# Rescheduling the hand-over from the output-projection tiles to the first gate/up unit: operand combinations, weight sums and the tile-6 transpose

A Trainium2 kernel in raw Bass for eight cores, reviewed for correctness before it was run.

## The reference

~~~python
import numpy as np
import jax
import jax.numpy as jnp
def _softmax(x, axis=-1):
    return jax.nn.softmax(x, axis=axis)
def _gelu(x):
    return jax.nn.gelu(x, approximate=True)
def _silu(x):
    return jax.nn.silu(x)
def _sigmoid(x):
    return jax.nn.sigmoid(x)
def _layernorm(x, axis=-1, eps=1e-5):
    m = jnp.mean(x, axis=axis, keepdims=True)
    v = jnp.var(x, axis=axis, keepdims=True)
    return (x - m) / jnp.sqrt(v + eps)
def _scatter_add(tgt, idx, src, axis=0):
    return tgt.at[idx].add(src)
def _segment_sum(src, seg, n):
    return jax.ops.segment_sum(src, seg, n)
kernel_name = 'mk_seq_preln_d1_jaxref_2048_12f9f8'
def setup_inputs(seed: int = 0):
    np.random.seed(seed)
    _w = jnp.asarray
    def _L0_attn_setup():
        import jax, jax.numpy as jnp
        import numpy as np
        D_MODEL = 2048
        NUM_HEADS = 32
        NUM_KV_HEADS = 8
        HEAD_DIM = D_MODEL // NUM_HEADS
        KV_DIM = NUM_KV_HEADS * HEAD_DIM
        key = jax.random.key(seed)
        ks = jax.random.split(key, 9)
        s = 1.0 / np.sqrt(D_MODEL)
        x = jax.random.normal(ks[0], (4, 1024, D_MODEL), dtype=jnp.float32)
        Wq = jax.random.uniform(ks[1], (D_MODEL, D_MODEL), jnp.float32, -s, s)
        bq = jax.random.uniform(ks[2], (D_MODEL,), jnp.float32, -s, s)
        Wk = jax.random.uniform(ks[3], (D_MODEL, KV_DIM), jnp.float32, -s, s)
        bk = jax.random.uniform(ks[4], (KV_DIM,), jnp.float32, -s, s)
        Wv = jax.random.uniform(ks[5], (D_MODEL, KV_DIM), jnp.float32, -s, s)
        bv = jax.random.uniform(ks[6], (KV_DIM,), jnp.float32, -s, s)
        Wo = jax.random.uniform(ks[7], (D_MODEL, D_MODEL), jnp.float32, -s, s)
        bo = jax.random.uniform(ks[8], (D_MODEL,), jnp.float32, -s, s)
        return {'x': x, 'Wq': Wq, 'bq': bq, 'Wk': Wk, 'bk': bk, 'Wv': Wv, 'bv': bv, 'Wo': Wo, 'bo': bo}
    _L0_attn_in = _L0_attn_setup()
    def _L0_ffn_setup():
        import jax, jax.numpy as jnp
        import numpy as np
        ZERO_POINT = 128.0
        def _dequant(wq, scale):
            return (wq.astype(jnp.float32) - ZERO_POINT) * scale[:, None]
        key = jax.random.key(seed)
        ks = jax.random.split(key, 7)
        H, I = (2048, 8192)
        B, S = (2, 2048)
        hidden_state = jax.random.normal(ks[0], (B, S, H), dtype=jnp.float32)
        gate_w = jax.random.randint(ks[1], (I, H), 0, 256, dtype=jnp.int32)
        up_w = jax.random.randint(ks[2], (I, H), 0, 256, dtype=jnp.int32)
        down_w = jax.random.randint(ks[3], (H, I), 0, 256, dtype=jnp.int32)
        gate_scale = jax.random.uniform(ks[4], (I,), dtype=jnp.float32) * 0.02
        up_scale = jax.random.uniform(ks[5], (I,), dtype=jnp.float32) * 0.02
        down_scale = jax.random.uniform(ks[6], (H,), dtype=jnp.float32) * 0.02
        return {'hidden_state': hidden_state, 'gate_w': gate_w, 'gate_scale': gate_scale, 'up_w': up_w, 'up_scale': up_scale, 'down_w': down_w, 'down_scale': down_scale}
    _L0_ffn_in = _L0_ffn_setup()
    _d = {
        "L0_attn_x": _L0_attn_in["x"],
        "L0_attn_Wq": _L0_attn_in["Wq"],
        "L0_attn_bq": _L0_attn_in["bq"],
        "L0_attn_Wk": _L0_attn_in["Wk"],
        "L0_attn_bk": _L0_attn_in["bk"],
        "L0_attn_Wv": _L0_attn_in["Wv"],
        "L0_attn_bv": _L0_attn_in["bv"],
        "L0_attn_Wo": _L0_attn_in["Wo"],
        "L0_attn_bo": _L0_attn_in["bo"],
        "L0_ffn_gate_w": _L0_ffn_in["gate_w"],
        "L0_ffn_gate_scale": _L0_ffn_in["gate_scale"],
        "L0_ffn_up_w": _L0_ffn_in["up_w"],
        "L0_ffn_up_scale": _L0_ffn_in["up_scale"],
        "L0_ffn_down_w": _L0_ffn_in["down_w"],
        "L0_ffn_down_scale": _L0_ffn_in["down_scale"],
    }
    _x0 = _d["L0_attn_x"]
    _d["L0_attn_x"] = jax.random.normal(jax.random.fold_in(jax.random.key(seed), 1), (4, 2048, 2048), dtype=_x0.dtype)
    del _x0
    return _d
def reference(L0_attn_x, L0_attn_Wq, L0_attn_bq, L0_attn_Wk, L0_attn_bk, L0_attn_Wv, L0_attn_bv, L0_attn_Wo, L0_attn_bo, L0_ffn_gate_w, L0_ffn_gate_scale, L0_ffn_up_w, L0_ffn_up_scale, L0_ffn_down_w, L0_ffn_down_scale):
    def _L0_attn_ref(x, Wq, bq, Wk, bk, Wv, bv, Wo, bo):
        import jax, jax.numpy as jnp
        import numpy as np
        D_MODEL = 2048
        NUM_HEADS = 32
        NUM_KV_HEADS = 8
        HEAD_DIM = D_MODEL // NUM_HEADS
        KV_DIM = NUM_KV_HEADS * HEAD_DIM
        B, S, _ = x.shape
        g = NUM_HEADS // NUM_KV_HEADS
        q = (x @ Wq + bq).reshape(B, S, NUM_HEADS, HEAD_DIM).transpose(0, 2, 1, 3)
        k = (x @ Wk + bk).reshape(B, S, NUM_KV_HEADS, HEAD_DIM).transpose(0, 2, 1, 3)
        v = (x @ Wv + bv).reshape(B, S, NUM_KV_HEADS, HEAD_DIM).transpose(0, 2, 1, 3)
        k = jnp.repeat(k, g, axis=1)
        v = jnp.repeat(v, g, axis=1)
        scores = jnp.einsum('bhqd,bhkd->bhqk', q, k) / np.sqrt(HEAD_DIM)
        attn = jax.nn.softmax(scores, axis=-1)
        ctx = jnp.einsum('bhqk,bhkd->bhqd', attn, v)
        ctx = ctx.transpose(0, 2, 1, 3).reshape(B, S, D_MODEL)
        return ctx @ Wo + bo
    def _L0_ffn_ref(hidden_state, gate_w, gate_scale, up_w, up_scale, down_w, down_scale):
        import jax, jax.numpy as jnp
        import numpy as np
        ZERO_POINT = 128.0
        def _dequant(wq, scale):
            return (wq.astype(jnp.float32) - ZERO_POINT) * scale[:, None]
        Wg = _dequant(gate_w, gate_scale)
        Wu = _dequant(up_w, up_scale)
        Wd = _dequant(down_w, down_scale)
        g = jnp.einsum('bsh,ih->bsi', hidden_state, Wg)
        u = jnp.einsum('bsh,ih->bsi', hidden_state, Wu)
        h = jax.nn.silu(g) * u
        return jnp.einsum('bsi,hi->bsh', h, Wd)
    x = L0_attn_x
    x = x + _L0_attn_ref(_layernorm(x, axis=-1), L0_attn_Wq, L0_attn_bq, L0_attn_Wk, L0_attn_bk, L0_attn_Wv, L0_attn_bv, L0_attn_Wo, L0_attn_bo)
    x = x + _L0_ffn_ref(_layernorm(x, axis=-1), L0_ffn_gate_w, L0_ffn_gate_scale, L0_ffn_up_w, L0_ffn_up_scale, L0_ffn_down_w, L0_ffn_down_scale)
    return x
~~~

## The kernel before

This version passed the check below.

Parts that the change does not touch are left out, as marked.

~~~python
import numpy as np
import ml_dtypes
import concourse.bass as bass
import concourse.mybir as mybir
from concourse.bass_utils import run_bass_kernel_spmd
from contextlib import ExitStack
F32 = mybir.dt.float32
BF16 = mybir.dt.bfloat16
I32 = mybir.dt.int32
U8 = mybir.dt.uint8
AF = mybir.ActivationFunctionType
ALU = mybir.AluOpType
AX = mybir.AxisListType
P = 128
D = 2048
S = 2048
TOK = 1024
KVD = 512
NH, NKV, HD = 32, 8, 64
II = 8192
EPS = 1e-5
KB = 1024
ARENA_BYTES = 203 * KB
# ... lines 24 to 31 left out
def build_program():
    nc = bass.Bass("TRN2", target_bir_lowering=False)
    xt = nc.dram_tensor("xt", [S, D], F32, kind="ExternalInput")
    wq = nc.dram_tensor("wq", [16, P, D], F32, kind="ExternalInput")
    wk = nc.dram_tensor("wk", [P, II], F32, kind="ExternalInput")
    wv = nc.dram_tensor("wv", [P, II], F32, kind="ExternalInput")
    wo = nc.dram_tensor("wo", [4, P, II], F32, kind="ExternalInput")
    bq2 = nc.dram_tensor("bq2", [P, 16], F32, kind="ExternalInput")
    bk2 = nc.dram_tensor("bk2", [P, 4], F32, kind="ExternalInput")
    bvb = nc.dram_tensor("bvb", [P, KVD], F32, kind="ExternalInput")
    bob = nc.dram_tensor("bob", [P, D], F32, kind="ExternalInput")
    gwt = nc.dram_tensor("gwt", [32, P, 4096], I32, kind="ExternalInput")
    uwt = nc.dram_tensor("uwt", [32, P, 4096], I32, kind="ExternalInput")
    dwt = nc.dram_tensor("dwt", [4, 8, P, 4096], I32, kind="ExternalInput")
    gs2 = nc.dram_tensor("gs2", [P, 64], F32, kind="ExternalInput")
    us2 = nc.dram_tensor("us2", [P, 64], F32, kind="ExternalInput")
    dsb_d = nc.dram_tensor("dsb", [P, D], F32, kind="ExternalInput")
    ident_d = nc.dram_tensor("ident", [P, P], BF16, kind="ExternalInput")
    out_d = nc.dram_tensor("out", [TOK, D], F32, kind="ExternalOutput")
    x2d = nc.dram_tensor("x2d", [TOK, D], F32, kind="Internal")
    hmd = nc.dram_tensor("hmd", [12, P, D], BF16, kind="Internal")
    with ExitStack() as ctx:
        def sbuf(name, shape, dtype):
            return ctx.enter_context(nc.sbuf_tensor(name, shape, dtype))
        def psum(name, shape, dtype):
            return ctx.enter_context(nc.psum_tensor(name, shape, dtype))
# ... lines 58 to 73 left out
        PS_A = psum("PS_A", [P, 1024], F32)
        PS_B = psum("PS_B", [P, 1024], F32)
        PS_C = psum("PS_C", [P, 1024], F32)
        PS_D = psum("PS_D", [P, 1024], F32)
        PS_TR = PS_D.bitcast(BF16)
        SEM = {}
        for _s in (["XDC", "XDI", "BOB", "WK", "WV"]
# ... lines 81 to 90 left out
            SEM[_s] = ctx.enter_context(nc.semaphore(_s))
        PE = SEM["PE"]
        ACT = SEM["ACT"]
        DVE = SEM["DVE"]
        GP = SEM["GP"]
        EL = {"t": [], "v": [], "s": [], "y": [], "g": []}
        C = dict(pe=0, act=0, dve=0, gp=0)
        DC = {k: 0 for k in SEM}
# ... lines 99 to 173 left out
        HT_KB = {0: 82, 1: 0, 2: 66, 3: 130}
# ... lines 175 to 184 left out
        WK = bfv(98 * KB, II)
        WV = bfv(114 * KB, II)
        def WQ(i):
            return bfv((130 + 4 * (i % 4)) * KB, D)
        XT_KB = [146, 154, 170, 178]
# ... lines 190 to 199 left out
        REC = f32v(178 * KB, 1024)
        BOB = f32v(182 * KB, D)
# ... lines 202 to 210 left out
        ORDER = [8, 9, 10, 11, 12, 13, 14, 15, 0, 1, 2, 3, 4, 5, 6, 7]
# ... lines 212 to 305 left out
        QLOC = [0, 2, 1, 3]
# ... lines 307 to 382 left out
        XSCHED = {4: [0], 5: [1, 2], 6: [3], 7: [4, 5]}
# ... lines 384 to 420 left out
        def divide(u):
# ... lines 422 to 426 left out
            for hh in range(2):
                cs = slice(hh * 512, hh * 512 + 512)
                r = v_op("reciprocal", REC[0:64, cs], CTU(u)[64:128, cs], inc=True)
            for hh, h in enumerate(_heads_of_pair(pj)):
                cs = slice(hh * 512, hh * 512 + 512)
                b = (h % 2) * 64
                if hh == 0:
# ... lines 434 to 475 left out
        WO_KB = {0: 98, 1: 114, 2: 98, 3: 114}
# ... lines 477 to 541 left out
                    ld_xc(w)
        for _ in fill:
            raise AssertionError
        def blk(kb, cols=512):
            return bfv(kb * KB, cols)
        SEQ = [0, 1, 4, 2, 5, 3, 6, 7]
        XR_KB = {0: 16, 1: 24, 4: 32, 2: 40, 5: 170, 3: 16, 6: 24, 7: 16}
        XR_PREV = {3: 0, 6: 1, 7: 3}
        def XR(tm):
            return f32v(XR_KB[tm] * KB, D)
        def HB2(tm):
            return bfv((198, 146)[SEQ.index(tm) % 2] * KB, D)
        XS_KB = {4: 32, 3: 40, 6: 48, 7: 56, 1: 150}
        def XS(j):
            return bfv(XS_KB[j] * KB, 4096)
        RAW_KB = [190, 98, 106, 114]
        def RAW(i):
            return bfv(RAW_KB[i % 4] * KB, 4096)
        SUM_KB = [158, 122]
        SUM_IDX = {5: 0, 1: 1, 2: 2, 7: 3, 6: 4}
        def SUM(i, j):
            return bfv((SUM_KB[i % 2] + 2 * SUM_IDX[j]) * KB, 1024)
        def WT(s):
            return f32v((132 + 4 * s) * KB, 512)
        def VT(s):
            return f32v((134 + 4 * s) * KB, 512)
        GS_IDX = {11: 0, 12: 1, 21: 2, 22: 3}
        def GSL(j):
            return bfv((140 + GS_IDX[j]) * KB, 512)
        PSALL = [PS_A, PS_B, PS_C, PS_D]
        def BK(i):
            return PSALL[i // 2][:, (i % 2) * 512:(i % 2) * 512 + 512]
        H2_KB = {(0, 0): 66, (1, 0): 74, (0, 1): 82, (1, 1): 90}
        def B_(hh, th):
            return bfv(H2_KB[(hh, th)] * KB, 4096).rearrange("p (c n) -> p c n", c=8)
        def xsv(j):
            return XS(j).rearrange("p (c n) -> p c n", c=8)
        hm_free = ([0 + 4 * i for i in range(8)] + [170 + 4 * i for i in range(5)])
        hm_home = {}
        for p_ in range(12):
            hm_home[p_] = [hm_free[p_] + b for b in range(4)]
        later = ([kb + b for kb in hm_free for b in range(4)]
                 + list(range(144, 150)) + [64, 65] + list(range(198, 203))
                 + list(range(74, 90)))
        late_first = later[48:] + later[:48]
        for p_ in range(12, 32):
            hm_home[p_] = late_first[4 * (p_ - 12):4 * (p_ - 12) + 4]
        reload_kb = [32 + 4 * i for i in range(8)] + [150 + 4 * i for i in range(4)]
        def HM(p, isub, th):
            return blk(hm_home[p][isub * 2 + th])
        raw_dma, pe_m, act_cen, dve_sum = {}, {}, {}, {}
        def load_raw(i):
            if i < 64:
                src = (gwt if i % 2 == 0 else uwt)[i // 2, :, :]
            else:
                src = dwt[(i - 64) // 8, DGRP[(i - 64) % 8], :, :]
            raw_dma[i] = ("RW%d" % (i % 4), g_dma("RW%d" % (i % 4), RAW(i), src))
        DGRP = [3, 4, 5, 6, 7, 0, 1, 2]
        def center(i, q):
            if q == 0:
                s_wait(*raw_dma[i])
            v = RAW(i)[:, q * 1024:(q + 1) * 1024]
            act_cen[i] = s_act(v, v, AF.Copy, bias=-128.0, inc=True)
        SUMS = {5: (0, 1, "add"), 1: (0, 3, "add"), 2: (2, 3, "add"),
                7: (1, 3, "subtract"), 6: (2, 0, "subtract")}
        def wsum(i, j):
            qa, qb, op = SUMS[j]
            v_wait(ACT, act_cen[i])
            v_wait(PE, pe_m.get((i - 2, j), 0))
            r = RAW(i)
            dve_sum[(i, j)] = v_op(
                "tensor_tensor", SUM(i, j), r[:, qa * 1024:(qa + 1) * 1024],
                r[:, qb * 1024:(qb + 1) * 1024], ALU_OF[op], inc=True)
        ALU_OF = {"add": ALU.add, "subtract": ALU.subtract}
        xd_xr, pe_wo, dve_x2, gp_xr, xd_x2o = {}, {}, {}, {}, {}
        pe_t2, act_t2, dve_xs = {}, {}, {}
        PS3 = [PS_A, PS_B, PS_C]
        WO2 = [bfv(kb * KB, II) for kb in (0, 130, 98, 114)]
        XRS = {16: 0, 24: 1, 32: 2, 40: 3, 170: 4}
        def n2(tm):
            return 16 + tm
        def ld_xr(tm):
            s = XRS[XR_KB[tm]]
            if tm == 0:
                y_wait(PE, pe_s[447])
            if tm == 1:
                y_wait(PE, pe_s[511])
            if tm in (4, 2):
                y_wait(PE, pe_x[511])
            if tm == 5:
                y_wait(DVE, dve_nm[31])
            if tm in XR_PREV:
                y_wait(DVE, dve_n[n2(XR_PREV[tm])])
            if tm < 4:
                y_wait("X2C%d" % tm, xd_x2c[12 + tm])
                src = x2d
            else:
                src = xt
            xd_xr[tm] = ("XR%d" % s, y_dma("XR%d" % s, XR(tm),
                                           src[tm * P:(tm + 1) * P, :]))
            if tm >= 4:
                g_wait(*xd_xr[tm])
                gp_xr[tm] = g_op("tensor_tensor", XR(tm), XR(tm), BOB, ALU.add)
        def wo_mm(tm, h, dcs):
            for dc in dcs:
                if tm == 4 and h == 0:
                    t_wait(DVE, dve_nm[31 if dc in (13, 15) else 30])
                for n in range(2):
                    mm(PS3[(2 * (tm - 4) + h) % 3][:, n * 512:n * 512 + 512],
                       CTXT(1, dc)[:, (tm - 4) * P:(tm - 3) * P],
                       WO2[2 * h + n][:, dc * 512:(dc + 1) * 512],
                       start=(dc == 0), stop=(dc == 15), inc=(dc == 15 and n == 1))
            pe_wo[(tm, h)] = C['pe']
        DC4 = [d for d in range(16) if d not in (13, 15)]
        def wo_tile(tm):
            if tm == 4:
                t_wait(ACT, act_e[511])
                t_wait(*wd_wo[4])
                t_wait(*wd_wo[5])
                wo_mm(4, 0, DC4)
                t_wait(*wd_wo[3])
                wo_mm(4, 1, DC4)
                wo_mm(4, 0, (13, 15))
                wo_mm(4, 1, (13, 15))
                return
            for h in range(2):
                idx = 2 * (tm - 4) + h
                t_wait(DVE, dve_ct[31] if idx == 2 else
                       dve_x2[(4 + (idx - 3) // 2, (idx - 3) % 2)])
                wo_mm(tm, h, range(16))
        def x2_tile(tm):
            for h in range(2):
                ps = PS3[(2 * (tm - 4) + h) % 3]
                v_wait(PE, pe_wo[(tm, h)])
                v_wait(GP, gp_xr[tm])
                sl = slice(h * 1024, h * 1024 + 1024)
                dve_x2[(tm, h)] = v_op("tensor_tensor", XR(tm)[:, sl], ps[:],
                                       XR(tm)[:, sl], ALU.add, inc=True)
                v_wait(DVE, dve_x2[(tm, h)])
                for c in (2 * h, 2 * h + 1):
                    bn = v_op("bn_stats", bns[tm][:, c * 6:(c + 1) * 6],
                              XR(tm)[:, c * 512:(c + 1) * 512], inc=True)
            y_wait(DVE, dve_x2[(tm, 1)])
            s = XRS[XR_KB[tm]]
            xd_x2o[tm] = y_dma("X2O%d" % s, x2d[tm * P:(tm + 1) * P, :], XR(tm))
            return bn
        def aggr2(tm, bn):
            v_wait(DVE, bn)
            dve_mv[n2(tm)] = v_op("bn_aggr", mv[tm][:, 0:2], bns[tm][:], inc=True)
            rstd(n2(tm))
        def norm2(tm):
            i = SEQ.index(tm)
            if tm < 4:
                v_wait(*xd_xr[tm])
            if i >= 2:
                v_wait(PE, pe_t2[(SEQ[i - 2], 1)])
            normalise(n2(tm), HB2(tm), XR(tm))
        def tr2(tm):
            i = SEQ.index(tm)
            t_wait(DVE, dve_n[n2(tm)])
            for h in range(2):
                if i:
                    t_wait(ACT, act_t2[(SEQ[i - 1], h)])
                else:
                    t_wait(DVE, max(fill_free.values()))
                for c in range(8):
                    c8 = h * 8 + c
                    t_trans(PS_TR[:, h * 1024 + c * P:h * 1024 + (c + 1) * P],
                            HB2(tm)[:, c8 * P:(c8 + 1) * P], inc=(c == 7))
                pe_t2[(tm, h)] = C['pe']
                s_wait(PE, pe_t2[(tm, h)])
                act_t2[(tm, h)] = s_act(
                    B_(h, tm // 4)[:, :, (tm % 4) * P:(tm % 4 + 1) * P],
                    PS_TR[:, h * 1024:(h + 1) * 1024]
                    .rearrange("p (c n) -> p c n", c=8), AF.Copy, inc=True)
        def xs_cols(tm):
            c = slice((tm - 4) * P, (tm - 3) * P)
            v_wait(ACT, act_t2[(tm, 1)] if tm < 7 else ev7["s"])
            for j, x, y, op in ((1, B_(0, 0), B_(1, 1), ALU.add),
                                (3, B_(0, 1), B_(1, 1), ALU.subtract),
                                (7, B_(1, 0), B_(1, 1), ALU.add),
                                (6, B_(0, 0), B_(0, 1), ALU.add)):
                dve_xs[j] = v_op("tensor_tensor", xsv(j)[:, :, c],
                                 x[:, :, c], y[:, :, c], op, inc=True)
        def tile7():
            for c in range(4):
                ps = PS3[(6 + c // 2) % 3][:, (c % 2) * 512:(c % 2) * 512 + 512]
                if c % 2 == 0:
                    t_wait(DVE, dve_x2[(5, 1) if c == 0 else (6, 0)])
                for dc in range(16):
                    mm(ps, CTXT(1, dc)[:, 384:512],
                       WO2[c][:, dc * 512:(dc + 1) * 512],
                       start=(dc == 0), stop=(dc == 15), inc=(dc == 15))
                v_wait(PE, C['pe'])
                v_wait(GP, gp_xr[7])
                v = XR(7)[:, c * 512:(c + 1) * 512]
                x2 = v_op("tensor_tensor", v, ps, v, ALU.add, inc=True)
                v_wait(DVE, x2)
                bn = v_op("bn_stats", bns[7][:, c * 6:(c + 1) * 6], v, inc=True)
                if c == 1:
                    fill_gap()
            pe_wo[(7, 1)] = C['pe']
            dve_x2[(7, 1)] = x2
            aggr2(7, bn)
            y_wait(DVE, x2)
            s_ = XRS[XR_KB[7]]
            xd_x2o[7] = y_dma("X2O%d" % s_, x2d[7 * P:8 * P, :], XR(7))
        def fill_gap():
            xs_cols(5)
            v_wait(ACT, act_t2[(3, 1)])
            dve_xs[4] = v_op("tensor_tensor", xsv(4), B_(1, 0), B_(0, 0),
                             ALU.subtract, inc=True)
        def norm7():
            v_wait(ACT, act_r[n2(7)])
            v_wait(PE, pe_t2[(6 - 1, 1)])
            n = {}
            for h in (1, 0):
                sl = slice(h * 1024, h * 1024 + 1024)
                n[h] = v_op("tensor_scalar", HB2(7)[:, sl], XR(7)[:, sl],
                            mv[7][:, 0:1], mv[7][:, 3:4], ALU.subtract, ALU.mult,
                            inc=True)
            for h in (1, 0):
                t_wait(DVE, n[h])
                t_wait(ACT, act_t2[(6, h)])
                for c in range(8):
                    c8 = h * 8 + c
                    t_trans(PS_TR[:, h * 1024 + c * P:h * 1024 + (c + 1) * P],
                            HB2(7)[:, c8 * P:(c8 + 1) * P], inc=(c == 7))
                pe_t2[(7, h)] = C['pe']
                dst = B_(h, 1)[:, :, 384:512]
                src = PS_TR[:, h * 1024:(h + 1) * 1024] \
                    .rearrange("p (c n) -> p c n", c=8)
                if h == 1:
                    v_wait(PE, pe_t2[(7, h)])
                    ev7["v"] = v_op("tensor_copy", dst, src, inc=True)
                else:
                    s_wait(PE, pe_t2[(7, h)])
                    ev7["s"] = s_act(dst, src, AF.Copy, inc=True)
        ev7 = {}
        for tm in (0, 1, 4, 2, 5):
            ld_xr(tm)
        for tm in range(4):
            aggr2(tm, dve_bn[12 + tm])
        norm2(0)
        ld_xr(3)
        norm2(1)
        ld_xr(6)
        wo_tile(4)
        tr2(0)
        tr2(1)
        for i in range(4):
            g_wait("X2C%d" % i, xd_x2c[12 + i])
        g_wait(PE, pe_wo[(4, 1)])
        load_raw(0)
        aggr2(4, x2_tile(4))
        norm2(2)
        norm2(4)
        wo_tile(5)
        tr2(4)
        tr2(2)
        aggr2(5, x2_tile(5))
        norm2(3)
        ld_xr(7)
        norm2(5)
        xs_cols(4)
        wo_tile(6)
        tr2(5)
        tr2(3)
        aggr2(6, x2_tile(6))
        norm2(6)
        for q in range(4):
            center(0, q)
        tile7()
        tr2(6)
        g_wait(PE, pe_wo[(7, 1)])
        for i in range(1, 4):
            load_raw(i)
        t_wait(ACT, act_cen[0])
        t_wait(DVE, max(dve_xs[4], dve_x2[(6, 1)]))
        B11 = [blk(66 + c) for c in range(8)]
        B22 = [blk(90 + c) for c in range(8)]
        def xop(j):
            if j == 2:
                return B11
            if j == 5:
                return B22
            return [XS(j)[:, c * 512:(c + 1) * 512] for c in range(8)]
        def wop(u, j):
            if j == 3:
                src = RAW(u)[:, 0:1024]
            elif j == 4:
                src = RAW(u)[:, 3072:4096]
            else:
                src = SUM(u, j)
            return [src[:, c * P:(c + 1) * P] for c in range(8)]
        xops = {j: xop(j) for j in range(1, 8)}
        act_s5, act_g, dve_w, dve_v, dve_v2 = {}, {}, {}, {}, {}
        dve_t11, dve_t22, dve_hm = {}, {}, {}
        xd_hsp, xd_hrl = {}, {}
        def product(u, j, bank, first, last):
            w = wop(u, j)
            for c in range(8):
                mm(BK(bank), w[c], xops[j][c], start=(first and c == 0),
                   stop=(c == 7), inc=(c == 7), skip=not first)
            pe_m[(u, j)] = C['pe']
        def gu_unit(u):
            p, up = divmod(u, 2)
            ba, bd, be = 3 * up, 3 * up + 1, 3 * up + 2
            W, V = WT(up), VT(up)
            def sums(j):
                if u + 1 < 64:
                    wsum(u + 1, j)
            def cen(q):
                center(u + 2, q)
            def hmid(pos, isub, th, src, ready):
                v_wait(ACT, act_g[(p, pos)])
                if pos == 12 and p == 0:
                    for tm in (4, 5, 6, 7):
                        v_wait("X2O%d" % XRS[XR_KB[tm]], xd_x2o[tm])
                    v_wait(GP, gp_xr[7])
                if pos == 12 and p in hm_war:
                    v_wait("HSP", hm_war[p])
                dve_hm[(p, pos)] = v_op(
                    "scalar_tensor_tensor", HM(p, isub, th), src,
                    us2b[:, 2 * p + isub:2 * p + isub + 1], GSL(pos),
                    ALU.mult, ALU.mult, inc=True)
            def gate(pos, isub, src):
                if p > 0:
                    s_wait(DVE, dve_hm[(p - 1, pos)])
                act_g[(p, pos)] = s_act(
                    GSL(pos), src, AF.Silu,
                    scale=gs2b[:, 2 * p + isub:2 * p + isub + 1], inc=True)
            if u == 0:
                product(0, 4, bd, True, False)
                norm7()
                xs_cols(6)
                v_wait(DVE, ev7["v"])
                xs_cols(7)
                for j in (5, 1, 2, 7, 6):
                    wsum(0, j)
                t_wait(DVE, ev7["v"])
            t_wait(DVE, max(dve_sum[(u, 5)], dve_t22.get(u - 2, 0)))
            product(u, 5, be, True, False)
            s_wait(PE, pe_m[(u, 5)])
            if u >= 2:
                if up:
                    s_wait(DVE, dve_hm[(p - 1, 11)])
                else:
                    s_wait(DVE, dve_t11[u - 2])
            act_s5[u] = s_act(W, BK(be), AF.Copy, inc=True)
            if u == 0:
                for q in range(4):
                    center(1, q)
            t_wait(ACT, act_cen[u])
            t_wait(DVE, dve_v2.get(u - 2, 0))
            if u:
                product(u, 4, bd, True, False)
            v_wait(ACT, act_s5[u])
            v_wait(PE, pe_m[(u, 4)])
            dve_w[u] = v_op("tensor_tensor", W, BK(bd), W, ALU.subtract, inc=True)
            sums(5)
            cen(0)
            cen(1)
            t_wait(DVE, max(dve_sum[(u, 1)], dve_t11.get(u - 2, 0), dve_xs[1]))
            product(u, 1, ba, True, False)
            v_wait(PE, pe_m[(u, 1)])
            v_wait(DVE, dve_w[u])
            if u >= 2 and not up:
                v_wait(ACT, act_g[(p - 1, 22)])
            dve_v[u] = v_op("tensor_tensor", V, BK(ba), W, ALU.add, inc=True)
            sums(1)
            t_wait(ACT, act_s5[u])
            product(u, 3, be, False, False)
            if up:
                v_wait(PE, pe_m[(u, 3)])
                hmid(12, 0, 1, BK(be), None)
            else:
                s_wait(PE, pe_m[(u, 3)])
                gate(12, 0, BK(be))
            sums(2)
            cen(2)
            t_wait(DVE, max(dve_w[u], dve_sum[(u, 2)]))
            product(u, 2, bd, False, True)
            if up:
                v_wait(PE, pe_m[(u, 2)])
                hmid(21, 1, 0, BK(bd), None)
            else:
                s_wait(PE, pe_m[(u, 2)])
                gate(21, 1, BK(bd))
                v_wait(ACT, act_g[(p, 21)])
            v_wait(DVE, dve_v[u])
            dve_v2[u] = v_op("tensor_tensor", V, V, BK(bd), ALU.subtract, inc=True)
            sums(7)
            cen(3)
            t_wait(DVE, max(dve_v[u], dve_sum[(u, 7)]))
            product(u, 7, ba, False, True)
            v_wait(PE, pe_m[(u, 7)])
            dve_t11[u] = v_op("tensor_tensor", W, BK(ba), W, ALU.add, inc=True)
            sums(6)
            if up:
                v_wait(DVE, dve_t11[u])
                hmid(11, 0, 0, W, None)
            else:
                s_wait(DVE, dve_t11[u])
                gate(11, 0, W)
            t_wait(DVE, dve_sum[(u, 6)])
            if up:
                t_wait(DVE, dve_hm[(p, 12)])
            else:
                t_wait(ACT, act_g[(p, 12)])
            product(u, 6, be, False, True)
            v_wait(PE, pe_m[(u, 6)])
            v_wait(DVE, dve_v2[u])
            dve_t22[u] = v_op("tensor_tensor", V, V, BK(be), ALU.add, inc=True)
            if up:
                v_wait(DVE, dve_t22[u])
                hmid(22, 1, 1, V, None)
            else:
                s_wait(DVE, dve_t22[u])
                gate(22, 1, V)
            if u + 4 < 96:
                g_wait(PE, pe_m[(u, 3)])
                g_wait(DVE, dve_sum[(u, 6)])
                load_raw(u + 4)
            if up and p < 12:
                y_wait(DVE, dve_hm[(p, 22)])
                y_wait(DVE, dve_hm[(p, 11)])
                xd_hsp[p] = y_dma("HSP", hmd[p, :, :], blk(hm_home[p][0], 2048))
        hm_war = {}
        for p in range(32):
            if p == 12:
                for p_ in range(12, 32):
                    hm_war[p_] = xd_hsp[11]
            gu_unit(2 * p)
            gu_unit(2 * p + 1)
        DSBv = f32v(122 * KB, D)
        y_wait(PE, pe_m[(63, 6)])
        xd_dsb = y_dma("DSB", DSBv, dsb_d[:])
        y_wait("HSP", xd_hsp[11])
        for p in range(12):
            xd_hrl[p // 4] = y_dma("HRL%d" % (p // 4), blk(reload_kb[p], 2048),
                                   hmd[p, :, :])
            hm_home[p] = [reload_kb[p] + b for b in range(4)]
        def X2P(tm):
            return f32v(((66 if tm < 4 else 82) + 2 * tm) * KB, 512)
        def TD(i):
            return f32v((132 + 2 * (i % 2)) * KB, 512)
        xd_xp, xd_op, dve_ev, pe_dn = {}, {}, {}, {}
        def ld_x2(q, tm):
            if q == 0:
                if tm == 0:
                    y_wait(PE, pe_m[(63, 2)])
            else:
                y_wait("OP%d" % tm, xd_op[(q - 1, tm)])
            xd_xp[(q, tm)] = y_dma(
                "XP%d" % tm, X2P(tm),
                x2d[tm * P:(tm + 1) * P, q * 512:(q + 1) * 512])
        for tm in range(8):
            ld_x2(0, tm)
        for c in range(32):
            q, cc = divmod(c, 8)
            grp = DGRP[cc]
            i = 64 + c
            t_wait(ACT, act_cen[i])
            if q == 0 and cc >= 5:
                t_wait("HRL%d" % (cc - 5), xd_hrl[cc - 5])
            if q == 0 and cc < 5:
                t_wait(DVE, dve_hm[(4 * grp + 3, 22)])
            for tm in range(8):
                if cc == 0:
                    if q == 0:
                        t_wait(DVE, dve_t22[62 if tm < 3 else 63])
                    else:
                        t_wait(DVE, dve_ev[(q - 1, tm)])
                for k in range(8):
                    pr, isub = 4 * grp + k // 2, k % 2
                    mm(BK(tm), HM(pr, isub, tm // 4)[:, (tm % 4) * P:
                                                     (tm % 4 + 1) * P],
                       RAW(i)[:, k * 512:(k + 1) * 512],
                       start=(cc == 0 and k == 0), stop=(cc == 7 and k == 7),
                       inc=(k == 7))
                if cc == 7:
                    v_wait(PE, C['pe'])
                    if q == 0 and tm == 0:
                        v_wait("DSB", xd_dsb)
                    n = 8 * q + tm
                    v_op("tensor_tensor", TD(n), BK(tm),
                         DSBv[:, q * 512:(q + 1) * 512], ALU.mult, inc=True)
                    v_wait("XP%d" % tm, xd_xp[(q, tm)])
                    v = X2P(tm)
                    dve_ev[(q, tm)] = v_op(
                        "tensor_tensor", v, v, TD(n), ALU.add,
                        inc=True, chain=True)
                    y_wait(DVE, dve_ev[(q, tm)])
                    xd_op[(q, tm)] = y_dma(
                        "OP%d" % tm,
                        out_d[tm * P:(tm + 1) * P, q * 512:(q + 1) * 512], v)
            pe_dn[c] = C['pe']
            if c + 4 < 32:
                g_wait(PE, pe_dn[c])
                load_raw(i + 4)
            if c + 2 < 32:
                for k in range(4):
                    center(i + 2, k)
            if cc == 7 and q < 3:
                for tm in range(8):
                    ld_x2(q + 1, tm)
        for tm in range(8):
            y_wait("OP%d" % tm, xd_op[(3, tm)])
        return _finish(nc, EL)
def _finish(nc, EL):
    with nc.Block() as block:
        @block.tensor
        def _(eng):
            for f in EL["t"]:
                f(eng)
        @block.vector
        def _(eng):
            for f in EL["v"]:
                f(eng)
        @block.scalar
        def _(eng):
            for f in EL["s"]:
                f(eng)
        @block.sync
        def _(eng):
            for f in EL["y"]:
                f(eng)
        @block.gpsimd
        def _(eng):
            for f in EL["g"]:
                f(eng)
    return nc
_cache = {}
def _get_program():
    if "p" not in _cache:
        _cache["p"] = build_program()
    return _cache["p"]
def make_in_maps(inputs):
# ... lines 1081 to 1137 left out
~~~

## The change

The change shortens the stretch between the last output-projection tiles and the first gate/up product. `XS(4)` is built one 128-column slice at a time as each normalised tile is transposed, instead of in one large subtract. `xs_cols(5)`, `xs_cols(6)`, `tr2(6)` and the first two weight sums of unit 0 move earlier, so that VectorE and TensorE work inside `tile7`. Unit 0 then has only tile 7's columns and three weight sums left to prepare.

~~~diff
--- before.py
+++ after.py
@@ -738,19 +738,25 @@
                 x2 = v_op("tensor_tensor", v, ps, v, ALU.add, inc=True)
                 v_wait(DVE, x2)
                 bn = v_op("bn_stats", bns[7][:, c * 6:(c + 1) * 6], v, inc=True)
                 if c == 1:
-                    fill_gap()
+                    xs4_cols(3)
+                    wsum(0, 5)
+                    tr2(6)
+                if c == 2:
+                    xs_cols(6)
             pe_wo[(7, 1)] = C['pe']
             dve_x2[(7, 1)] = x2
             aggr2(7, bn)
+            wsum(0, 1)
             y_wait(DVE, x2)
             s_ = XRS[XR_KB[7]]
             xd_x2o[7] = y_dma("X2O%d" % s_, x2d[7 * P:8 * P, :], XR(7))
-        def fill_gap():
-            xs_cols(5)
-            v_wait(ACT, act_t2[(3, 1)])
-            dve_xs[4] = v_op("tensor_tensor", xsv(4), B_(1, 0), B_(0, 0),
+        def xs4_cols(tm):
+            c = slice(tm * P, (tm + 1) * P)
+            v_wait(ACT, act_t2[(tm, 1)])
+            dve_xs[4] = v_op("tensor_tensor", xsv(4)[:, :, c],
+                             B_(1, 0)[:, :, c], B_(0, 0)[:, :, c],
                              ALU.subtract, inc=True)
         def norm7():
             v_wait(ACT, act_r[n2(7)])
             v_wait(PE, pe_t2[(6 - 1, 1)])
@@ -795,25 +801,28 @@
         load_raw(0)
         aggr2(4, x2_tile(4))
         norm2(2)
         norm2(4)
+        xs4_cols(0)
+        xs4_cols(1)
         wo_tile(5)
         tr2(4)
         tr2(2)
         aggr2(5, x2_tile(5))
         norm2(3)
         ld_xr(7)
         norm2(5)
         xs_cols(4)
+        xs4_cols(2)
         wo_tile(6)
         tr2(5)
         tr2(3)
         aggr2(6, x2_tile(6))
+        xs_cols(5)
         norm2(6)
         for q in range(4):
             center(0, q)
         tile7()
-        tr2(6)
         g_wait(PE, pe_wo[(7, 1)])
         for i in range(1, 4):
             load_raw(i)
         t_wait(ACT, act_cen[0])
@@ -873,12 +882,11 @@
                     scale=gs2b[:, 2 * p + isub:2 * p + isub + 1], inc=True)
             if u == 0:
                 product(0, 4, bd, True, False)
                 norm7()
-                xs_cols(6)
                 v_wait(DVE, ev7["v"])
                 xs_cols(7)
-                for j in (5, 1, 2, 7, 6):
+                for j in (2, 7, 6):
                     wsum(0, j)
                 t_wait(DVE, ev7["v"])
             t_wait(DVE, max(dve_sum[(u, 5)], dve_t22.get(u - 2, 0)))
             product(u, 5, be, True, False)
~~~

## The check

The check is the build for the chip, then a run in the instruction-level simulator with its race detector on. The run must end, and the outputs must be finite and agree with the reference within bounds. The ways it can end:

A. it passes
B. a data race: two accesses to the same memory (SBUF, PSUM or DRAM) that nothing orders, a PSUM bank conflict among them
C. a semaphore race: a wait that different increments can meet, or an increment or clear that is not ordered with a wait and can change what the wait sees
D. deadlock or hang: instructions wait on each other for ever, whether the build finds the cycle, the simulator stops, or the run times out
E. NaN or inf turns up in an output or on the way
F. wrong values: finite, but they differ from the reference by more than the check allows
G. a read of memory that was never written or still holds another tile's data, or an access out of bounds
H. the build refuses the kernel: no space, an operand or instruction that the hardware rules do not allow, or a check of the builder such as low-precision accumulation
I. the chip stops the program with an error

## The review, before the run

The kernel synchronises by hand, so each moved operation must keep the orderings that its old position gave to its neighbours.

**1. `XS(3)` into `product(0, 3)` (least trusted).** In unit 0, VectorE runs `norm7()`, then `xs_cols(7)`, which writes columns 384:512 of `XS` in the order 1, 3, 7, 6.

- Before, `wsum(0, 5)` and `wsum(0, 1)` followed all four writes. The TensorE waits on `dve_sum[(0, 5)]` and `dve_sum[(0, 1)]` therefore covered every `XS` write.
- Now both sums are issued in or at the end of `tile7`, ahead of `norm7()`.
- `t_wait(DVE, max(dve_sum[(u, 1)], dve_t11.get(u - 2, 0), dve_xs[1]))` therefore resolves to `dve_xs[1]`, the first of the four operations. The `XS(3)` write has the next count.
- `product(u, 3, be, False, False)` reads all 512 columns of each `XS(3)` chunk after only `t_wait(ACT, act_s5[u])`.
- `act_s5[0]` waits on `pe_m[(0, 5)]`. That product's VectorE wait is now `ev7["v"]`, which precedes `xs_cols(7)`.

No path runs from the VectorE write of `XS(3)` to the TensorE read. `product(0, 1)` probably gives enough time for the value to be right, but time is not an ordering.

**2. `XS(4)` over `XR(4)`.** `XR_KB[4]` and `XS_KB[4]` are both 32, and each view is 8 KB.

- `x2_tile(4)` starts `y_dma("X2O%d" % s, x2d[...], XR(tm))`, which reads that area.
- The new `xs4_cols(0)` and `xs4_cols(1)` follow `norm2(4)` and wait only on `act_t2[(0, 1)]` and `act_t2[(1, 1)]`.
- The first visible VectorE wait on that store is in `hmid`, at `pos == 12 and p == 0`, much later.
- The old full write sat after `v_wait(GP, gp_xr[7])`. That wait follows a later load on the same sync queue, an indirect ordering if the queue is taken as in order. The new position lacks even that.
- The 1 MB store can still be reading while VectorE overwrites 256-byte runs. Those bytes would reach `x2d` and then the output. The Trainium skill, "DMA: Bandwidth & Descriptors", says only the full completion count shows that a transfer is done.

**3. `SUM(0, 5)` at 158–160 KB during `tile7`.** TensorE still reads `CTXT(1, dc)` for `c` = 2 and 3 at that point, and `wsum` has no wait covering those reads. The address of `CTXT` is in the omitted lines, so this stays open.

**Checked and found safe**

- `product(0, 4)`: it writes `BK(1)`, the second half of `PS_A`. `dve_xs[4]` now comes from `xs4_cols(3)`, still after the `c == 1` read of that bank.
- `product(0, 5)`: it writes `BK(2)` in `PS_B`. The early `dve_sum[(0, 5)]` no longer covers the `c == 2` read, but the retained `t_wait(DVE, ev7["v"])` does. That wait also covers `B22`.
- `product(0, 2)`: it waits on `dve_w[0]`, after all of `xs_cols(7)`. Products 7 and 6 come later still.
- `tr2(6)` inside `tile7`: `dve_n[n2(6)]` and `act_t2[(3, h)]` are both produced earlier, and PS_D is separate from tile 7's PS_A and PS_B.
- Deadlock: VectorE's `act_cen[0]` wait depends on `load_raw(0)`, released by `pe_wo[(4, 1)]`. `xs_cols(6)` waits on tile-6 copies whose transposes precede the `c == 2` matmuls. No cycle.
- Counts: `v_wait(PE, C['pe'])` at `c == 2` includes the increments of `tr2(6)`, which were issued earlier on the same engine.
- `HB2(7)`: reuse of 146 KB is covered by the `act_t2[(3, 1)]` wait in `xs4_cols(3)`.
- Arithmetic: the four `xs4_cols` slices cover 0:512 exactly once, with the same operands and subtraction. The remaining wsum list `(2, 7, 6)` completes the five.
- Shapes and dtypes are unchanged, and every dictionary key is filled before use.

Two unordered pairs follow from visible lines. Final values may well be right for the first, so the race detector is the likely reporter.

Chances: A 9%, B 81%, C 1%, D 2%, E 1%, F 4%, G 1%, H 1%, I 0%.

Forecast: B.

## The result

The version failed with a data race.

~~~text
RaceCondition: Single-core race (core 0)
WRITE(arena) without proper synchronization with prior op READ(arena) which is DVE instruction #400, but this WRITE is only synchronized with DVE instructions through #398.
Prior Instruction I-12351 : DVE TensorScalarPtr out=[dt.bfloat16@arena_set+101376:[[103936, 128], [1, 2048]]] in=[dt.float32@arena_set+8192:[[51968, 128], [1, 2048]], dt.float32@mv4_set:[[4, 128], [1, 1]], dt.float32@mv4_set+3:[[4, 128], [1, 1]]] op0=AluOpType.subtract reverse0=False op1=AluOpType.mult reverse1=False apply_transpose=False is_tensor_scalar_addr=False is_scalar_tensor_tensor=False is_tensor_tensor_scan=False negate_second_output=False  update:S[DVE]++1
Current Instruction I-12353 : DVE TensorTensor out=[dt.bfloat16@arena_set+16384:[[103936, 128], [512, 8], [1, 128]]] in=[dt.bfloat16@arena_set+37888:[[103936, 128], [512, 8], [1, 128]], dt.bfloat16@arena_set+33792:[[103936, 128], [512, 8], [1, 128]]] op=AluOpType.subtract  update:S[DVE]++1
~~~

## The repair

A later version passed the same check. Against the failing version:

~~~diff
--- before.py
+++ after.py
@@ -539,19 +539,19 @@
             if n == 16 * 16:
                 y_wait(PE, pe_0)
                 for w in range(4):
                     ld_xc(w)
         for _ in fill:
             raise AssertionError
         def blk(kb, cols=512):
             return bfv(kb * KB, cols)
         SEQ = [0, 1, 4, 2, 5, 3, 6, 7]
-        XR_KB = {0: 16, 1: 24, 4: 32, 2: 40, 5: 170, 3: 16, 6: 24, 7: 16}
+        XR_KB = {0: 16, 1: 24, 4: 56, 2: 40, 5: 170, 3: 16, 6: 24, 7: 16}
         XR_PREV = {3: 0, 6: 1, 7: 3}
         def XR(tm):
             return f32v(XR_KB[tm] * KB, D)
         def HB2(tm):
             return bfv((198, 146)[SEQ.index(tm) % 2] * KB, D)
         XS_KB = {4: 32, 3: 40, 6: 48, 7: 56, 1: 150}
         def XS(j):
             return bfv(XS_KB[j] * KB, 4096)
         RAW_KB = [190, 98, 106, 114]
@@ -611,19 +611,19 @@
             r = RAW(i)
             dve_sum[(i, j)] = v_op(
                 "tensor_tensor", SUM(i, j), r[:, qa * 1024:(qa + 1) * 1024],
                 r[:, qb * 1024:(qb + 1) * 1024], ALU_OF[op], inc=True)
         ALU_OF = {"add": ALU.add, "subtract": ALU.subtract}
         xd_xr, pe_wo, dve_x2, gp_xr, xd_x2o = {}, {}, {}, {}, {}
         pe_t2, act_t2, dve_xs = {}, {}, {}
         PS3 = [PS_A, PS_B, PS_C]
         WO2 = [bfv(kb * KB, II) for kb in (0, 130, 98, 114)]
-        XRS = {16: 0, 24: 1, 32: 2, 40: 3, 170: 4}
+        XRS = {16: 0, 24: 1, 56: 2, 40: 3, 170: 4}
         def n2(tm):
             return 16 + tm
         def ld_xr(tm):
             s = XRS[XR_KB[tm]]
             if tm == 0:
                 y_wait(PE, pe_s[447])
             if tm == 1:
                 y_wait(PE, pe_s[511])
             if tm in (4, 2):
@@ -711,18 +711,21 @@
                 pe_t2[(tm, h)] = C['pe']
                 s_wait(PE, pe_t2[(tm, h)])
                 act_t2[(tm, h)] = s_act(
                     B_(h, tm // 4)[:, :, (tm % 4) * P:(tm % 4 + 1) * P],
                     PS_TR[:, h * 1024:(h + 1) * 1024]
                     .rearrange("p (c n) -> p c n", c=8), AF.Copy, inc=True)
         def xs_cols(tm):
             c = slice((tm - 4) * P, (tm - 3) * P)
             v_wait(ACT, act_t2[(tm, 1)] if tm < 7 else ev7["s"])
+            if tm == 4:
+                v_wait(DVE, dve_n[n2(4)])
+                v_wait("X2O2", xd_x2o[4])
             for j, x, y, op in ((1, B_(0, 0), B_(1, 1), ALU.add),
                                 (3, B_(0, 1), B_(1, 1), ALU.subtract),
                                 (7, B_(1, 0), B_(1, 1), ALU.add),
                                 (6, B_(0, 0), B_(0, 1), ALU.add)):
                 dve_xs[j] = v_op("tensor_tensor", xsv(j)[:, :, c],
                                  x[:, :, c], y[:, :, c], op, inc=True)
         def tile7():
             for c in range(4):
                 ps = PS3[(6 + c // 2) % 3][:, (c % 2) * 512:(c % 2) * 512 + 512]
@@ -732,26 +735,26 @@
                     mm(ps, CTXT(1, dc)[:, 384:512],
                        WO2[c][:, dc * 512:(dc + 1) * 512],
                        start=(dc == 0), stop=(dc == 15), inc=(dc == 15))
                 v_wait(PE, C['pe'])
                 v_wait(GP, gp_xr[7])
                 v = XR(7)[:, c * 512:(c + 1) * 512]
                 x2 = v_op("tensor_tensor", v, ps, v, ALU.add, inc=True)
                 v_wait(DVE, x2)
                 bn = v_op("bn_stats", bns[7][:, c * 6:(c + 1) * 6], v, inc=True)
+                dve_x2[(7, c // 2)] = x2
                 if c == 1:
                     xs4_cols(3)
                     wsum(0, 5)
                     tr2(6)
                 if c == 2:
                     xs_cols(6)
             pe_wo[(7, 1)] = C['pe']
-            dve_x2[(7, 1)] = x2
             aggr2(7, bn)
             wsum(0, 1)
             y_wait(DVE, x2)
             s_ = XRS[XR_KB[7]]
             xd_x2o[7] = y_dma("X2O%d" % s_, x2d[7 * P:8 * P, :], XR(7))
         def xs4_cols(tm):
             c = slice(tm * P, (tm + 1) * P)
             v_wait(ACT, act_t2[(tm, 1)])
             dve_xs[4] = v_op("tensor_tensor", xsv(4)[:, :, c],
@@ -820,19 +823,19 @@
         xs_cols(5)
         norm2(6)
         for q in range(4):
             center(0, q)
         tile7()
         g_wait(PE, pe_wo[(7, 1)])
         for i in range(1, 4):
             load_raw(i)
         t_wait(ACT, act_cen[0])
-        t_wait(DVE, max(dve_xs[4], dve_x2[(6, 1)]))
+        t_wait(DVE, dve_x2[(7, 0)])
         B11 = [blk(66 + c) for c in range(8)]
         B22 = [blk(90 + c) for c in range(8)]
         def xop(j):
             if j == 2:
                 return B11
             if j == 5:
                 return B22
             return [XS(j)[:, c * 512:(c + 1) * 512] for c in range(8)]
         def wop(u, j):
@@ -843,18 +846,20 @@
             else:
                 src = SUM(u, j)
             return [src[:, c * P:(c + 1) * P] for c in range(8)]
         xops = {j: xop(j) for j in range(1, 8)}
         act_s5, act_g, dve_w, dve_v, dve_v2 = {}, {}, {}, {}, {}
         dve_t11, dve_t22, dve_hm = {}, {}, {}
         xd_hsp, xd_hrl = {}, {}
         def product(u, j, bank, first, last):
             w = wop(u, j)
+            if u == 0 and j in dve_xs:
+                t_wait(DVE, dve_xs[j])
             for c in range(8):
                 mm(BK(bank), w[c], xops[j][c], start=(first and c == 0),
                    stop=(c == 7), inc=(c == 7), skip=not first)
             pe_m[(u, j)] = C['pe']
         def gu_unit(u):
             p, up = divmod(u, 2)
             ba, bd, be = 3 * up, 3 * up + 1, 3 * up + 2
             W, V = WT(up), VT(up)
             def sums(j):
@@ -904,19 +909,19 @@
             t_wait(DVE, dve_v2.get(u - 2, 0))
             if u:
                 product(u, 4, bd, True, False)
             v_wait(ACT, act_s5[u])
             v_wait(PE, pe_m[(u, 4)])
             dve_w[u] = v_op("tensor_tensor", W, BK(bd), W, ALU.subtract, inc=True)
             sums(5)
             cen(0)
             cen(1)
-            t_wait(DVE, max(dve_sum[(u, 1)], dve_t11.get(u - 2, 0), dve_xs[1]))
+            t_wait(DVE, max(dve_sum[(u, 1)], dve_t11.get(u - 2, 0)))
             product(u, 1, ba, True, False)
             v_wait(PE, pe_m[(u, 1)])
             v_wait(DVE, dve_w[u])
             if u >= 2 and not up:
                 v_wait(ACT, act_g[(p - 1, 22)])
             dve_v[u] = v_op("tensor_tensor", V, BK(ba), W, ALU.add, inc=True)
             sums(1)
             t_wait(ACT, act_s5[u])
             product(u, 3, be, False, False)
~~~

## Which parts matter

Each of these was run through the same check:

- only the part of the repair at lines 720 to 741 (from `for j, x, y, op in ((1, B_(0, 0), B_(1, 1), ALU.add),`) of the failing version: failed with a data race, as before
- only the part of the repair at lines 748 to 748 (from `dve_x2[(7, 1)] = x2`) of the failing version: failed with a data race, as before
- only the part of the repair at lines 852 to 913 (from `for c in range(8):`) of the failing version: failed with a data race, as before
- the repair without its part at lines 748 to 748 (from `dve_x2[(7, 1)] = x2`) of the failing version: passed the check
- the repair without its part at lines 829 to 829 (from `t_wait(DVE, max(dve_xs[4], dve_x2[(6, 1)]))`) of the failing version: passed the check
- the repair without its part at lines 852 to 913 (from `for c in range(8):`) of the failing version: failed with a data race ("RaceCondition: Single-core race (core 0) / READ(arena) without proper synchronization with prior op WRITE(arena) which is DVE instruction #433, but this READ is only synchronized with DVE instructions through #431. / Prior Instruction I-12419 : DVE TensorTensor out=[dt.bfloat16@arena_set+16768:[[103936, 128], [512, 8], [1, 128]]] in=[dt.bfloat16@arena_set+38272:[[103936, 128], [512, 8], [1, 128]], dt.bfloat16@arena_set+34176:[[103936, 128], [512, 8], [1, 128]]] op=AluOpType.subtract  update:S[DVE]++1")

## Why

**The pair.** The tool's offsets decode exactly, counted in elements of the printed dtype.

- Prior read: fp32 at 8192 is 32 KB, which is `XR(4)`. Its output, bf16 at 101376, is 198 KB, which is `HB2(4)`, and its scalars come from `mv4`. This is the normalisation issued by `norm2(4)`, DVE #400.
- Current write: bf16 at 16384 is also 32 KB, with eight runs of 128. Its inputs at 37888 and 33792 are 74 KB and 66 KB, `B_(1, 0)` and `B_(0, 0)`. This is `xs4_cols(0)` writing `XS(4)`.

`XR_KB` and `XS_KB` both place tile or operand 4 at 32, and each view takes 8 KB.

**Why nothing orders them.** The change issues `xs4_cols(0)` and `xs4_cols(1)` directly after `norm2(4)`.

- Their only wait is `v_wait(ACT, act_t2[(tm, 1)])`. For tiles 0 and 1 it leads back through `tr2` to `dve_n[n2(0)]` and `dve_n[n2(1)]`, both earlier than `norm2(4)`.
- The detector asks for a semaphore path even within VectorE. It finds one only through #398, two short of the read.
- The version before wrote `XS(4)` after `v_wait(ACT, act_t2[(3, 1)])`. That leads back to `norm2(3)`, which follows `norm2(4)` on VectorE, so the read was covered.

**What removes it.** `XR_KB` moves tile 4 to 56, and the `XRS` key follows because `XRS[XR_KB[tm]]` looks it up. `XR(4)` and `XS(4)` are then disjoint.

- The move puts `XR(4)` over `XS(7)`, which `xs_cols(4)` writes. The two new waits there cover `norm2(4)` and the `X2O2` store.
- By visible lines the first wait duplicates order: `act_t2[(4, 1)]` already follows `dve_n[n2(4)]`. The store wait has no such substitute nearby.
- This is a cure: the overlap is gone, and the new one is ordered.

Three parts were run alone, none of them containing the move, and all three failed as before. Both passing reductions contain it. The move alone, and the repair without it, were not run.

**The rest of the repair.**

- Dropping `dve_x2[(7, 1)] = x2` is not needed: the repair without it passed.
- Changing the wait to `t_wait(DVE, dve_x2[(7, 0)])` is not needed either.
- The part at 852 to 913 is needed within the full repair, and the reason counts out. `dve_x2[(7, 0)]` ends as the `c == 1` add. Its `bn_stats` and `xs4_cols(3)` follow. The failing run names write #433, columns 384:512 of `XS(4)`, with sync through #431. So the relaxed wait no longer covers `XS(4)`, and the wait inside `product` restores it. The failing version's `max(dve_xs[4], dve_x2[(6, 1)])` did cover it.

**Not settled.** Two further pairs may also have raced in the failing version: the `XR(4)` store against `xs4_cols(0)`, and `XS(3)` against `product(0, 3)`. The repair takes the first pair's memory apart and orders the second, but no printed message names either. `normalise` and `rstd` are left out, so the identity of #398 is not shown.

## On a chip

For the reported pair nothing shown proves harm: both instructions run in order on VectorE, and the Trainium skill (VectorE: DVE Perf Modes) describes a pipeline drain and measures stale data between consecutive VectorE operations for a read after a write; it gives no such measurement for a write after a read. The same early write has no visible wait on the `X2O2` store that reads `XR(4)`, so by the code a chip could send overwritten bytes to `x2d` and the output; no run shows this.

## The review in hindsight

The letter was right, and so were the buffer and the writing instruction. Item 2 put `XR(4)` and `XS(4)` both at 32 KB and saw that `xs4_cols(0)` waits only on `act_t2[(0, 1)]`.

The reading side was a different one. The review says the new calls "follow `norm2(4)` and wait only on" those counts, then looks only at the store. It does not take up `norm2(4)`'s own read of `XR(4)`, which VectorE's program order alone does not settle for this detector. Tracing `act_t2[(0, 1)]` back to `dve_n[n2(0)]` would have shown that the semaphore path stops before `norm2(4)`. The kernel's own `v_wait(DVE, ...)` lines between dependent VectorE operations were the hint that such order must be explicit.

The place marked least trusted, `XS(3)` into `product(0, 3)`, was not what the tool reported. The argument for it still stands on the visible lines and the repair adds a wait that covers it. The run without that part stopped at `XS(4)` instead, so it neither confirms nor refutes the claim.

## What to carry to other kernels

When a write moves earlier in a hand-synchronised kernel, list every reader of the bytes at its destination, including instructions on the same engine and DMA stores, and trace each wait back to the count it really covers. In this check a same-engine write after a read needed a semaphore path too. When a wait is relaxed, as in the repair, recount which later operations it used to cover.
